# Graph attention with sorted prefix sums, then sliced-token attention

A Trainium2 kernel in Tile, and a series of changes to it. Each change is traced through the code, then its result is given.

For each batch element the kernel normalises 512 tokens, runs an MLP and graph-attention layers, then a softmax over slices, attention between slice tokens and an output product. `sorted_attention` ranks the tokens by key, scatters their rows into the DRAM tile `pile`, loads them back as `hs`, and builds suffix and prefix sums per 32-row block. `carry` adds the totals of the other blocks, the sums go to the DRAM tile `table`, and each token fetches one row of it at its `cuts` index. `Recorder` collects the instructions with their overlaps and slot needs, puts them in its own order and emits them. Tile then places the semaphores and hands out the slots of the SBUF and PSUM pools.

## The inputs

The reference program's inputs, by name, type and shape:

~~~text
x: float32 [32, 512, 256]
adj: int32 [512, 512]
L0_gnn_mlp1_w: float32 [256, 512]
L0_gnn_mlp1_b: float32 [512]
L0_gnn_mlp2_w: float32 [512, 256]
L0_gnn_mlp2_b: float32 [256]
L0_gnn_W_fc: float32 [512, 512]
L0_gnn_a_fc: float32 [1024, 1]
L0_gnn_W_hand: float32 [256, 256]
L0_gnn_a_hand: float32 [512, 1]
L0_ffn_W_fx: float32 [256, 512]
L0_ffn_b_fx: float32 [512]
L0_ffn_W_x: float32 [256, 512]
L0_ffn_b_x: float32 [512]
L0_ffn_W_slice: float32 [64, 64]
L0_ffn_b_slice: float32 [64]
L0_ffn_W_q: float32 [64, 64]
L0_ffn_W_k: float32 [64, 64]
L0_ffn_W_v: float32 [64, 64]
L0_ffn_W_out: float32 [512, 256]
L0_ffn_b_out: float32 [256]
L0_ffn_temperature: float32 [1, 8, 1, 1]
~~~

## The kernel

This version passes the check below. Parts that the changes do not touch are left out, as marked.

~~~python
from contextlib import ExitStack
import concourse.bass as bass
import concourse.tile as tile
from concourse import mybir
from concourse._compat import with_exitstack
from concourse.bass_types import dram_disjoint_views
F32 = mybir.dt.float32
I32 = mybir.dt.int32
BF16 = mybir.dt.bfloat16
AF = mybir.ActivationFunctionType
OP = mybir.AluOpType
AX = mybir.AxisListType
ENGINES = ("tensor", "vector", "scalar", "gpsimd", "sync")
TURNS = {
    "load": 319.6, "norm1": -404.4, "mlp1": -401, "h": -366.8, "factors": -359, "p": -366.2,
    "table": -315.7, "pv": -312.3, "o1": -732.1, "mlp2": -257, "h2": -531.8, "e": -286.8,
    "p2": -503.7, "pv2": -297, "norm2": -513.6, "w": -145.8, "sums": -134.2, "s1T": -348.5,
    "tokens": -199, "att": -307.6, "vo": -140.1, "gg": -92.4, "out": -450.2,
}
PERIOD, SPARE = 67.69, 0.01
HEAD = (
    (0, -3, 0, 517, -144, 3, -228, 223, -35, -57, -25, -80, -270, 241, 18, 0, -333, -173, -74,
     -130, 0, -465, 9),
    (583, 138, 380, -942, -595, -307, -409, -139, -214, 0, -462, 576, 98, -103, -288, 0, -521,
     0, -7, 14, -298, 2, 454),
    (0, 0, -363, 17, -33, -136, -316, 0, -191, -490, -16, -14, -228, 0, 0, 8, -161, -1, 0, -237,
     2, 2, 10),
)
TAIL = (
    (1, 443, 1402, -12, -56, -231, 13, -16, 0, 0, -11, -130, 0, -21, 47, 71, -5, 187, 31, 0,
     183, 3, 500),
    (199, 0, -1297, -1, 232, 0, 0, 240, -20, 34, -351, 50, -179, -164, 1045, 138, 0, 66, -44,
     -716, -49, -9, 68),
    (22, 40, 443, 0, -2, -126, 123, 858, 305, 106, -18, -104, 0, -15, -1, -104, 227, 0, -173, 0,
     0, 175, 7),
)
SAMPLE, SETUP = 8, 15.0
FLIPPED = ("xn", "u", "e", "o2", "w", "xn2")
P, Q = 128, 32
ALPHA = 0.2
SMALL, GAP = 1e-22, 1e-30
MASKED = -4.5e16
class Recorder:
    SIGNAL = 0.06
    DRAIN = 0.17
    ISSUE, BEGIN, LAND, BEHIND = 0.45, 2.2, 0.0, 3.6
    SWITCH = 0.1
    INDEXED = 1.5
    KEPT = 1
    AHEAD = 6
    def __init__(self, nc):
        self.nc, self.ops, self.logs, self.age, self.step = nc, [], {}, -1, ""
        self.joint, self.stand = False, {}
        for engine in ENGINES:
            setattr(self, engine, _Recording(self, engine))
    def _region(self, ap):
        if ap.space == bass.MemoryType.PSUM:
            return 0, P, 1
        if ap.space == bass.MemoryType.DRAM:
            parts, first, start, rest = 1, 0, ap.offset, ap.ap
        else:
            (pitch, parts), *rest = ap.ap
# ... lines 63 to 75 left out
    def take(self, engine, method, args, kwargs):
# ... lines 77 to 88 left out
        op.cost, op.lag = self._cost(op, outs[0], ins)
        before = {}
        for aps, writes in ((ins, False), (outs, True)):
            for ap in aps:
                if not hasattr(ap.tensor, "tag"):
# ... lines 94 to 99 left out
                for entry in log.entries:
# ... lines 101 to 104 left out
                    if (writes or owrites) and olo < hi and lo < ohi and obits & bits:
                        before[other.index] = other
                    if not (writes and lo <= olo and ohi <= hi and not obits & ~bits):
                        kept.append(entry)
# ... lines 109 to 114 left out
        def words(ap):
            return ap.size() // ap.ap[0][1]
# ... lines 117 to 174 left out
        def start_of(op):
            t = op.ready
            for log in op.logs:
                if log not in until:
                    kept = self.KEPT if log.bufs > self.KEPT and op.age > oldest and log.psum else 0
                    if len(slots[log.tag]) <= kept or turn[log.queue][0] is not log:
                        return None
                    t = max(t, min(slots[log.tag]))
            return t
# ... lines 184 to 267 left out
    def emit(self):
        for op in self.order():
            getattr(getattr(self.nc, op.engine), op.method)(*op.args, **op.kwargs)
class _Log:
    def __init__(self, ap, age):
        tensor = ap.tensor
        self.name, self.tag, self.bufs = tensor.name, tensor.tag, tensor.tag_meta.bufs
        self.psum = ap.space == bass.MemoryType.PSUM
        self.queue = self.tag, age if self.psum or self.tag.startswith(("stage", "u_", "m_")) else 0
        self.entries = []
class _Op:
    def __init__(self, engine, method, args, kwargs, age, step, index):
        self.engine, self.method, self.args, self.kwargs = engine, method, args, kwargs
        self.age, self.step, self.index = age, step, index
        self.logs, self.after, self.moving = [], [], 0.0
    def __lt__(self, other):
        return self.index < other.index
class _Recording:
    def __init__(self, recorder, engine):
        self._recorder, self._engine = recorder, engine
    def __getattr__(self, method):
        def take(*args, **kwargs):
            self._recorder.take(self._engine, method, args, kwargs)
        return take
# ... lines 292 to 318 left out
):
    B, N, D = x.shape
    HID = mlp1_w.shape[1]
    HH = HID // 2
    NT = N // P
    KD = D // P
    KH = HID // P
    HEADS = temperature.shape[1]
    G = W_slice.shape[1]
    C = W_slice.shape[0]
    INNER = HEADS * C
    NP = INNER // P
    assert G == C == 64 and HEADS * G == 512 and N == 512 and HID == 512 and D == 256
    nc = Recorder(tc.nc)
    sbuf = ctx.enter_context(tc.tile_pool(name="sbuf", bufs=1))
    psum = ctx.enter_context(tc.tile_pool(name="psum", bufs=1, space=bass.MemoryType.PSUM))
    dram = ctx.enter_context(tc.tile_pool(name="dram", bufs=1, space=bass.MemoryType.DRAM))
    def ts(i, n=P):
        return slice(i * n, (i + 1) * n)
    def new(name, shape, bufs=1, tag=None, dtype=F32):
        return sbuf.tile(list(shape), dtype, name=name, tag=tag or name, bufs=bufs)
    def mm_tile(shape):
        return psum.tile(shape, F32, tag="mm", name="mm", bufs=5)
    def tr_tile(shape):
        return psum.tile(shape, F32, tag="tr", name="tr", bufs=3)
    def sm_tile(shape):
        return tr_tile(shape)
    EDGES = (0, B - 1)
    def flip(src, dst):
        nc.vector.transpose(dst, src.rearrange("p (c i) -> p c i", i=Q))
    def by_dma(what, b):
        return what in FLIPPED and b not in EDGES
    def gather(what, stage, dst):
        blocks, width = stage.shape[1:]
        scr = dram.tile([blocks, Q, P // Q, width], F32, name="scr", tag=f"scr_{what}", bufs=2)
        for a in range(P // Q):
            nc.sync.dma_start(
                scr[:, :, a, :].rearrange("c r j -> r c j"), stage[ts(a, Q), :, :]
            )
        nc.sync.dma_start(
            dst, scr.rearrange("(k c) r a j -> (c r) k (a j)", c=P // Q)
        )
    def swapped(cols):
        return cols.rearrange("p (t a i) -> p a t i", t=NT, i=Q)
    def med(name, shape=(P, 4, 256)):
        return new(name, shape, bufs=2, tag="med")
    def row(name, shape=(P, 512), tag=None):
        return new(name, shape, bufs=2, tag=tag)
    def small(name, shape, dtype=F32):
        return new(name, shape, bufs=3, dtype=dtype)
    def bcast_dram(ap, n):
        return bass.AP(tensor=ap.tensor, offset=ap.offset, ap=[[0, P], [1, n]])
    xt = {}
    def load_x(b):
        if b < B:
            xt[b] = new("xt", [P, NT, D])
            rows = x[b].rearrange("(p t) d -> p t d", p=P)
            for t in range(0, NT, NT // 2 if b == 0 else NT):
                n = NT // 2 if b == 0 else NT
                nc.sync.dma_start(xt[b][:, t : t + n], rows[:, t : t + n])
    warm = new("warm", [P, 1])
    nc.vector.memset(warm, 0.0)
    nc.scalar.activation(warm, warm, AF.Exp)
    ident = new("ident", [P, P])
    nc.gpsimd.memset(ident, 0.0)
    nc.gpsimd.affine_select(
        out=ident, in_=ident, compare_op=OP.not_equal, fill=1.0, base=0,
        pattern=[[-1, P]], channel_multiplier=1,
    )
    load_x(0)
    w1 = new("w1", [P, KD, HID])
    nc.sync.dma_start(w1, mlp1_w.rearrange("(k p) f -> p k f", p=P))
    b1 = new("b1", [P, KH])
    nc.scalar.dma_start(b1, mlp1_b.rearrange("(m p) -> p m", p=P))
    wfc = new("wfc", [P, KH, 2, HH + 1])
    for s in range(2):
        nc.scalar.dma_start(
            wfc[:, :, s, :HH], W_fc[:, ts(s, HH)].rearrange("(k p) f -> p k f", p=P)
        )
    def logits(a, width):
        ab = med("ab", (P, 2, HID))
        nc.sync.dma_start(
            ab[:, :, :width],
            bass.AP(tensor=a.tensor, offset=a.offset, ap=[[0, P], [width, 2], [1, width]]),
        )
        for k in range(width // P):
            for s in range(2):
                scr = row("m")
                if width == HID:
                    w_k, wa = wfc[:, k, :, :HH], wfc[:, k, s, HH : HH + 1]
                    a_s = ab[:, s, :].rearrange("p (s f) -> p s f", s=2)
                    scr_k = scr.rearrange("p (s f) -> p s f", s=2)
# ... lines 411 to 413 left out
                nc.vector.scalar_tensor_tensor(
                    scr_k, w_k, 1.0, a_s, op0=OP.mult, op1=OP.mult, accum_out=wa
                )
    logits(a_fc, HID)
    nc.step = "setup"
    w2 = new("w2", [P, KH, D])
    nc.sync.dma_start(w2, mlp2_w.rearrange("(k p) f -> p k f", p=P))
    b2 = new("b2", [P, KD])
    nc.sync.dma_start(b2, mlp2_b.rearrange("(m p) -> p m", p=P))
    wh = new("wh", [P, KD, D + 2])
    nc.sync.dma_start(wh[:, :, :D], W_hand.rearrange("(k p) f -> p k f", p=P))
    logits(a_hand, D)
    wfx = new("wfx", [P, KD, INNER])
    nc.sync.dma_start(wfx, W_fx.rearrange("(k p) f -> p k f", p=P))
    def less_last(w, source, bias):
        last = row("m")
        nc.sync.dma_start(last, bcast_dram(source[D - 1], INNER))
        for k in range(KD):
            nc.vector.tensor_tensor(w[:, k, :], w[:, k, :], last, op=OP.subtract)
        nc.sync.dma_start(w[P - 1 : P, KD - 1, :], bias.rearrange("(p f) -> p f", p=1))
    less_last(wfx, W_fx, b_fx)
    bout = new("bout", [P, D])
    nc.sync.dma_start(bout, bcast_dram(b_out, D))
    nc.vector.tensor_scalar(bout, bout, 1.0 / HEADS, None, op0=OP.mult)
    before = new("before", [P, 2 * N - P])
    nc.gpsimd.memset(before, GAP)
    nc.gpsimd.affine_select(
        out=before, in_=before, compare_op=OP.is_gt, fill=0.0, base=N - P,
        pattern=[[-1, 2 * N - P]], channel_multiplier=1,
    )
    rows = new("rows", [P, P // Q])
    nc.gpsimd.memset(rows, 1.0)
    nc.gpsimd.affine_select(
        out=rows, in_=rows, compare_op=OP.is_ge, fill=0.0, base=0,
        pattern=[[-Q, P // Q]], channel_multiplier=1,
    )
    nc.gpsimd.affine_select(
# ... lines 451 to 453 left out
    tri = new("tri", [P, 2, Q])
    nc.gpsimd.memset(tri, 1.0)
    nc.gpsimd.affine_select(
        out=tri[:, 0], in_=tri[:, 0], compare_op=OP.is_ge, fill=0.0, base=0,
        pattern=[[-1, Q]], channel_multiplier=1,
    )
    nc.gpsimd.affine_select(
        out=tri[:, 1], in_=tri[:, 1], compare_op=OP.is_gt, fill=0.0, base=0,
        pattern=[[1, Q]], channel_multiplier=-1,
    )
    for r in range(1, P // Q):
        nc.sync.dma_start(tri[ts(r, Q)], tri[:Q])
    pick = new("pick", [P, P])
    for r in range(P // Q):
        nc.vector.tensor_copy(
            pick[:, ts(r, Q)].rearrange("p (c e) -> p c e", e=8),
            ident.rearrange("p (c k e) -> p c k e", c=4, e=8)[:, :, 0, :],
        )
    digits = new("digits", [P, 4])
    number = new("number", [P, 1], dtype=I32)
    nc.gpsimd.iota(number, pattern=[[0, 1]], base=0, channel_multiplier=1)
    left = new("left", [P, 1])
    nc.vector.tensor_copy(left, number)
    nc.vector.memset(digits, 0.0)
    for d, (unit, n) in enumerate(((Q, 4), (8, 4), (4, 2))):
        digit = digits[:, d : d + 1]
        for k in range(1, n):
            nc.vector.scalar_tensor_tensor(
                digit, left, float(k * unit), digit, op0=OP.is_ge, op1=OP.add
            )
        nc.vector.scalar_tensor_tensor(left, digit, -float(unit), left, op0=OP.mult, op1=OP.add)
    of_s, of_t = digits[:, 3:4], digits[:, 2:3]
    nc.vector.tensor_scalar(of_s, of_t, -1.0, 1.0, op0=OP.mult, op1=OP.add)
    nc.vector.tensor_tensor(left, left, digits[:, 0:1], op=OP.subtract)
    nc.vector.scalar_tensor_tensor(
        left, digits[:, 1:2], 4.0, left, op0=OP.mult, op1=OP.add
    )
    carry = new("carry", [P, 2, NT])
    for c in range(NT):
        for s, (op, of) in enumerate(((OP.is_gt, of_s), (OP.is_lt, of_t))):
            nc.vector.tensor_scalar(
                carry[:, s, c : c + 1], left, 4.0 * c, of, op0=op, op1=OP.mult
            )
    neg1 = new("neg1", [P, 1])
    nc.vector.memset(neg1, -1.0)
    mhalf = new("mhalf", [P, NT])
    nc.vector.memset(mhalf, -0.5)
    mbias = new("mbias", [P, NT, N], dtype=BF16)
    weff = new("weff", [P, KD, INNER])
    wvo = new("wvo", [P, NP, D])
    wqk = new("wqk", [P, P])
    adjt = new("adjt", [P, NT, N], tag="wT", dtype=I32)
    for t in range(NT):
        nc.sync.dma_start(
            adjt[ts(t, Q)], adj.rearrange("(a i t) j -> t i a j", t=NT, i=Q)[t]
        )
    for t in range(NT):
# ... lines 511 to 514 left out
        nc.vector.tensor_scalar(
            mbias[:, t, :], mbias[:, t, :], -1.0, -MASKED, op0=OP.add, op1=OP.mult
        )
    temp = new("temp", [P, HEADS])
    nc.sync.dma_start(temp, bcast_dram(temperature, HEADS))
    nc.vector.tensor_scalar(temp, temp, 0.1, 5.0, op0=OP.max, op1=OP.min)
    rtemp = new("rtemp", [P, HEADS])
# ... lines 522 to 525 left out
    def twice(src):
        t = setup[:, next(free), :]
        nc.vector.memset(t, 0.0)
        for s in range(2):
            nc.sync.dma_start(t[ts(s, C), ts(s, C)], src)
        return t
    def twice_transposed(src):
        pt = tr_tile([P, P])
        nc.tensor.transpose(pt, twice(src), ident)
        tT = setup[:, next(free), :]
        nc.scalar.copy(tT, pt)
        return tT
    ws2 = twice(W_slice)
    wx = new("wx", [P, KD, INNER], tag="med", bufs=2)
    nc.sync.dma_start(wx, W_x.rearrange("(k p) f -> p k f", p=P))
    less_last(wx, W_x, b_x)
    bsl = new("bsl", [P, G], tag="lw")
    nc.gpsimd.memset(bsl, 0.0)
    nc.sync.dma_start(bsl[P - 1 : P], b_slice.rearrange("(p f) -> p f", p=1))
    for k in range(KD):
        pt = tr_tile([P, INNER])
        for p in range(NP):
            nc.tensor.transpose(pt[:, ts(p)], wx[:, k, ts(p)], ident)
        wxT = row("u")
        nc.scalar.copy(wxT, pt)
        pw = mm_tile([P, INNER])
        for p in range(NP):
            nc.tensor.matmul(pw[:, ts(p)], wxT[:, ts(p)], ws2, start=True, stop=True)
        weff3 = weff[:, k, :].rearrange("p (h g) -> p h g", g=G)
        pw3 = pw.rearrange("p (h g) -> p h g", g=G)
        if k < KD - 1:
            nc.vector.tensor_tensor(weff3, pw3, rtemp_b, op=OP.mult)
            continue
        nc.vector.tensor_tensor(
            weff3, pw3, bsl[:, None, :].to_broadcast([P, HEADS, G]), op=OP.add
        )
        nc.vector.tensor_tensor(weff3, weff3, rtemp_b, op=OP.mult)
    wqT = twice_transposed(W_q)
    wkT = twice_transposed(W_k)
    pw = mm_tile([P, P])
    nc.tensor.matmul(pw, wqT, wkT, start=True, stop=True)
    nc.vector.tensor_copy(wqk, pw)
    wo = new("wo", [P, NP, D], tag="med", bufs=2)
    for a in range(2):
        for s in range(2):
            nc.sync.dma_start(
                wo[ts(a, C), s::2, :],
                W_out.rearrange("(b a s c) f -> a s c b f", a=2, s=2, c=C)[a, s],
            )
    wv2T = twice_transposed(W_v)
    for p in range(NP):
        pv = mm_tile([P, D])
        nc.tensor.matmul(pv, wv2T, wo[:, p, :], start=True, stop=True)
        nc.vector.tensor_copy(wvo[:, p, :], pv)
    def layernorm(src, dst, name, width=D):
        st = new(name + "_st", [P, NT, tc.nc.vector.BN_STATS_DIM], bufs=2)
        mv = small(name + "_mv", [P, NT, tc.nc.vector.BN_AGGR_DIM])
        for t in range(NT):
            nc.vector.bn_stats(st[:, t, :], src[:, t, :])
        for t in range(NT):
            nc.vector.bn_aggr(mv[:, t, :], st[:, t, :])
        rstd = small(name + "_rstd", [P, NT])
        nc.gpsimd.tensor_scalar(rstd, mv[:, :, 1], 1e-5, None, op0=OP.add)
        nc.gpsimd.tensor_tensor(rstd, rstd, mhalf, op=OP.pow)
        for t in range(NT):
            nc.vector.tensor_scalar(
                dst[:, t, :width], src[:, t, :width], mv[:, t, 0:1], rstd[:, t : t + 1],
                op0=OP.subtract, op1=OP.mult,
            )
    def transpose_features(what, b, src, dst, swap):
        if by_dma(what, b):
            stage = new(what + "_stage", [P, D // Q, P], tag="stage4")
# ... lines 598 to 601 left out
        for k in range(KD):
            pt = tr_tile([P, N])
            for t in range(NT):
                nc.tensor.transpose(pt[:, ts(t)], src[:, t, ts(k)], ident)
            if swap:
                nc.scalar.copy(dst[:, k, :].rearrange("p (a t i) -> p a t i", t=NT, i=Q), swapped(pt))
            else:
                nc.scalar.copy(dst[:, k, :], pt)
    def elu_elu(parts, m, u):
        (v0, rd0, cols0), (v1, rd1, cols1) = parts
        nc.vector.tensor_scalar(u[:, cols0], v0, rd0, None, op0=OP.mult)
        nc.scalar.activation(u[:, cols1], v1, AF.Copy, scale=rd1)
        nc.vector.tensor_scalar(m, u, 0.0, None, op0=OP.min)
        nc.scalar.activation(m, m, AF.Exp)
        nc.scalar.activation(m, m, AF.Exp, bias=neg1)
        nc.vector.scalar_tensor_tensor(u, m, -1.0, u, op0=OP.add, op1=OP.max)
    TB = 3
    def weights(ex, f2, f2m):
        nc.vector.tensor_scalar(ex[:, 0], f2, f2m, None, op0=OP.subtract)
        nc.vector.tensor_scalar(ex[:, 1], f2, f2m, ALPHA, op0=OP.subtract, op1=OP.mult)
        nc.scalar.activation(ex, ex, AF.Exp)
    def tall(name, shape):
        return new(name, shape, bufs=TB, tag="tb")
    def sorted_attention(b, h, f1, f2, f2m, beta, o0T):
        W = HID + 1
        halves = (slice(0, HH + 1), slice(HH + 1, W))
        key = small("key", [P, NT])
        nc.vector.scalar_tensor_tensor(key, f2, -1.0, f2, op0=OP.mult, op1=OP.max)
        nc.vector.scalar_tensor_tensor(key, key, SMALL, f2, op0=OP.is_ge, op1=OP.mult)
        pt = tr_tile([P, N])
        for i in range(NT):
            nc.tensor.transpose(pt[:, ts(i)], key[:, i : i + 1].to_broadcast([P, P]), ident)
        keys = row("keys", tag="m")
        nc.scalar.copy(keys, pt)
        rank, above = small("rank", [P, NT]), small("above", [P, NT])
        for t in range(NT):
            at = N - P - t * P
            nc.vector.scalar_tensor_tensor(
                row("less", tag="m"), keys, key[:, t : t + 1], before[:, at : at + N],
                op0=OP.subtract, op1=OP.is_lt, accum_out=rank[:, t : t + 1],
            )
        ranks, cuts = small("ranks", [P, NT], I32), small("cuts", [P, NT], I32)
        nc.vector.tensor_copy(ranks, rank)
        for t in range(NT):
            nc.scalar.activation(
                row("more", tag="u"), keys, AF.Sign, bias=f1[:, t : t + 1],
                accum_out=above[:, t : t + 1],
            )
        nc.vector.tensor_scalar(above, above, -0.5, N / 2.0, op0=OP.mult, op1=OP.add)
        nc.vector.tensor_scalar(cuts, above, N - 1.0, 0.0, op0=OP.min, op1=OP.max)
        swap = small("swap", [P, 2, NT], I32)
        nc.vector.tensor_scalar(swap[:, 0], cuts, 7, None, op0=OP.logical_shift_right)
        nc.vector.tensor_scalar(
            swap[:, 1], cuts, 5, 3, op0=OP.logical_shift_right, op1=OP.bitwise_and
        )
        nc.vector.tensor_tensor(swap[:, 0], swap[:, 1], swap[:, 0], op=OP.subtract)
        nc.vector.scalar_tensor_tensor(
            cuts, swap[:, 0], P - Q, cuts, op0=OP.mult, op1=OP.add
        )
        low = small("low", [P, NT])
        nc.vector.tensor_scalar(low, f1, f2m, 0.0, op0=OP.add, op1=OP.max)
        nc.scalar.activation(low, low, AF.Exp, scale=-beta)
        nc.vector.memset(f1, 1.0)
        pile = dram.tile([N, W + 1], F32, name="pile", tag=f"pile{b}", bufs=1)
        for t, view in enumerate(dram_disjoint_views(pile, NT)):
            nc.stand[view.tensor.name] = pile[ts(t)]
            nc.gpsimd.indirect_dma_start(
                out=view, out_offset=bass.IndirectOffsetOnAxis(ap=ranks[:, t : t + 1], axis=0),
                in_=h[:, t].rearrange("p s f -> p (s f)"), in_offset=None,
            )
        hs = new("hs", [P, NT, W + 1])
        nc.sync.dma_start(hs, pile.rearrange("(c p) f -> p c f", p=P))
        nc.step = "p"
        ex = small("ex", [P, 2, NT])
        weights(ex, hs[:, :, W], f2m)
        lw = new("lw", [P, 2, NT, Q])
        gw = new("gw", [P, NT, 4, 2, P // Q])
        for s in range(2):
            nc.vector.tensor_tensor(
                lw[:, s], tri[:, s, None, :].to_broadcast([P, NT, Q]),
                ex[:, s, :, None].to_broadcast([P, NT, Q]), op=OP.mult,
            )
            nc.vector.tensor_tensor(
                gw[:, :, :, s, :], rows[:, None, None, :].to_broadcast([P, NT, 4, P // Q]),
                ex[:, s, :, None, None].to_broadcast([P, NT, 4, P // Q]), op=OP.mult,
            )
        sums = tall("sums", [P, W])
        for cols in halves:
            pm = mm_tile([P, HH + 1])[:, : cols.stop - cols.start]
            nc.joint = True
            for c in range(NT):
                nc.tensor.matmul(
                    pm[ts(c, Q)], gw[:, c].rearrange("p k s r -> p (k s r)"), hs[:, c, cols],
                    start=True, stop=True,
                )
            nc.joint = False
            nc.scalar.copy(sums[:, cols], pm)
        totals = new("totals", [P, W])
        for cols in halves:
            pm = mm_tile([P, HH + 1])[:, : cols.stop - cols.start]
            nc.tensor.matmul(pm, pick, sums[:, cols], start=True, stop=True)
            nc.scalar.copy(totals[:, cols], pm)
        nc.step = "table"
        table = dram.tile([N, 2 * W], F32, name="table", tag=f"table{b}", bufs=1)
        for cols in halves:
            for s in range(2):
                n = cols.stop - cols.start
                pms = [mm_tile([P, HH + 1])[:, :n] for r in range(P // Q)]
                nc.joint = True
                for r, pm in enumerate(pms):
                    for c in range(NT):
                        nc.tensor.matmul(
                            pm[ts(c, Q)], lw[ts(r, Q), s, c, :], hs[ts(r, Q), c, cols],
                            start=True, stop=False,
                        )
                for r, pm in enumerate(pms):
                    for c in range(NT):
                        nc.tensor.matmul(
                            pm[ts(c, Q)], carry[ts(r, Q), s, c : c + 1].to_broadcast([Q, Q]),
                            totals[ts(r, Q), cols], start=False, stop=True,
                        )
                nc.joint = False
                tb = tall("tb", [P, NT, n])
                for r, pm in enumerate(pms):
                    nc.scalar.copy(tb[:, r, :], pm)
                at = s * W + cols.start
                nc.sync.dma_start(table[:, at : at + n].rearrange("(r p) f -> p r f", p=P), tb)
        nc.step = "pv"
        o1T = new("o1T", [P, KH, N])
        stage = new("u_stage", [P, HID // Q, P], bufs=2, tag="stage")
        for i in range(NT):
            v = tall("v", [P, 2 * W])
            nc.gpsimd.indirect_dma_start(
                out=v, out_offset=None, in_=table,
                in_offset=bass.IndirectOffsetOnAxis(ap=cuts[:, i : i + 1], axis=0),
            )
            nc.vector.scalar_tensor_tensor(
                v[:, :W], v[:, W:], low[:, i : i + 1], v[:, :W], op0=OP.mult, op1=OP.add
            )
            rd = small("rd", [P, 1])
            nc.vector.reciprocal(rd, v[:, HH : HH + 1])
            u, m = row("u"), row("m")
            elu_elu([(v[:, :HH], rd, ts(0, HH)), (v[:, HH + 1 : W], rd, ts(1, HH))], m, u)
            flip(u, stage[:, :, ts(i, Q)])
        nc.step = "o1"
        gather("u", stage, o1T)
        for m in range(KH):
            o1 = o1T[:, m, :].rearrange("p (t a i) -> p t a i", t=NT, i=Q)
            nc.vector.tensor_tensor(o1, o1, swapped(o0T[:, m, :]), op=OP.add)
        return o1T
    def front(b):
        nc.step = "load"
        if b:
            load_x(b)
        nc.step = "norm1"
        xn = new("xn", [P, NT, D])
        layernorm(xt[b], xn, "ln1")
        xnT = new("xnT", [P, KD, N])
        transpose_features("xn", b, xn, xnT, True)
        nc.step = "mlp1"
        o0T = new("o0T", [P, KH, N], bufs=2)
        for m in range(KH):
            pm = mm_tile([P, N])
# ... lines 765 to 923 left out
    def back(b, x1):
# ... lines 925 to 929 left out
        if by_dma("xn2", b):
            raw = new("xn2_raw", [P, KD, N], tag="o2T")
            transpose_features("xn2", b, xn, raw, True)
            for k in range(KD):
                nc.scalar.copy(
                    xnT[:, k, :].rearrange("p (t a i) -> p t a i", t=NT, i=Q), swapped(raw[:, k, :])
                )
        else:
            transpose_features("xn2", b, xn, xnT, False)
        nc.step = "w"
        w = new("w", [P, NT, INNER], tag="o0T" if b == B - 1 else None, bufs=1 + (b == B - 1))
        wT = new("wT", [P, NP, N], tag="o1T" if b == B - 1 else None)
        if by_dma("w", b):
            stage_w = new("w_stage", [P, INNER // Q, P], bufs=2, tag="stage")
        for t in range(NT):
            pm = mm_tile([P, INNER])
            for k in range(KD):
                nc.tensor.matmul(
# ... lines 948 to 951 left out
            pm3 = pm.rearrange("p (h g) -> p h g", g=G)
            mx = small("mx", [P, HEADS])
            nc.vector.tensor_reduce(mx, pm3, axis=AX.X, op=OP.max)
            nc.vector.tensor_tensor(
                w3, pm3, mx[:, :, None].to_broadcast([P, HEADS, G]), op=OP.subtract
            )
            nc.scalar.activation(wt, wt, AF.Exp)
            rs = small("rs", [P, HEADS])
            nc.vector.tensor_reduce(rs, w3, axis=AX.X, op=OP.add)
            nc.vector.reciprocal(rs, rs)
            nc.vector.tensor_tensor(
                w3, w3, rs[:, :, None].to_broadcast([P, HEADS, G]), op=OP.mult
            )
            if by_dma("w", b):
                flip(wt, stage_w[:, :, ts(t, Q)])
                continue
            pt = tr_tile([P, NP, P])
            for p in range(NP):
                nc.tensor.transpose(pt[:, p, :], w[:, t, ts(p)], ident)
            nc.scalar.copy(wT[:, :, ts(t)], pt)
        nc.step = "sums"
        s1T = med("s1T", (P, KD, INNER))
        for k in reversed(range(KD)):
            pm = mm_tile([P, INNER])
            for t in range(NT):
                nc.tensor.matmul(
                    pm, xn[:, t, ts(k)], w[:, t, :], start=(t == 0), stop=(t == NT - 1)
                )
            nc.scalar.copy(s1T[:, k, :], pm)
        if by_dma("w", b):
            raw = new("w_raw", [P, NP, N], tag="w")
            gather("w", stage_w, raw)
            for p in range(NP):
                nc.scalar.copy(
                    wT[:, p, :].rearrange("p (t a i) -> p t a i", t=NT, i=Q), swapped(raw[:, p, :])
                )
        nc.step = "s1T"
        line = dram.tile([NP, 2, G], F32, name="line", tag="line", bufs=2)
        nc.sync.dma_start(
            line.rearrange("(o p) s g -> o (p s g)", o=1), s1T[P - 1 : P, KD - 1, :]
        )
        rn = new("rn", [P, NP, G], tag="mean")
        for s in range(2):
            nc.sync.dma_start(
                rn[ts(s, C)],
                bass.AP(
                    tensor=line.tensor, offset=line.offset + s * G,
                    ap=[[0, C], [2 * G, NP], [1, G]],
                ),
            )
        nc.vector.tensor_scalar(rn, rn, 1e-5, None, op0=OP.add)
        nc.vector.reciprocal(rn, rn)
        nc.step = "tokens"
        nc.joint = True
        pm = mm_tile([P, 2, 2, G])
        for p in range(NP):
            for k in range(KD):
                for s in range(2):
                    nc.tensor.matmul(
                        pm[ts(s, C), p % 2, p // 2, :], wfx[:, k, ts(2 * p + s, C)],
                        s1T[:, k, ts(2 * p + s, G)],
                        start=(k == 0), stop=(k == KD - 1),
                    )
        nc.joint = False
        tok = new("tok", [P, 2, 2, G])
        nc.vector.tensor_tensor(
            tok, pm, rn.rearrange("c (p d) g -> c d p g", d=2), op=OP.mult
        )
        pq = mm_tile([P, 2, 2, G])
        nc.tensor.matmul(pq, wqk, tok, start=True, stop=True)
        q = new("q", [P, 2, 2, G])
        nc.scalar.copy(q, pq)
        def quarters(dst, left, right):
            nc.joint = True
            for j in range(2):
                for r in range(2):
                    for c in range(2):
                        nc.tensor.matmul(
                            dst(r, c, j), left(r, c, j), right(r, c, j), start=True, stop=True
                        )
            nc.joint = False
        psc = [sm_tile([P, 2, G]) for s in range(2)]
        quarters(
            lambda s, a, d: psc[s][ts(a, G), d, :],
            lambda s, a, d: q[ts(s, C), a, d, :],
            lambda s, a, d: tok[ts(s, C), a, d, :],
        )
        nc.step = "att"
        amax = small("amax", [P, 2, 2])
        sc = new("sc2", [P, 2, 2, G])
        for s in range(2):
            nc.vector.tensor_reduce(amax[:, s], psc[s], axis=AX.X, op=OP.max)
            nc.vector.tensor_tensor(
                sc[:, s], psc[s], amax[:, s, :, None].to_broadcast([P, 2, G]), op=OP.subtract
            )
        nc.scalar.activation(sc, sc, AF.Exp, scale=C ** -0.5)
        ra = small("ra", [P, 2, 2])
        nc.vector.tensor_reduce(ra, sc, axis=AX.X, op=OP.add)
        nc.vector.reciprocal(ra, ra)
        nc.vector.tensor_tensor(
            sc, sc, ra[:, :, :, None].to_broadcast([P, 2, 2, G]), op=OP.mult
        )
        nc.step = "vo"
        pt = tr_tile([P, 2, P])
        for a in range(2):
            nc.tensor.transpose(pt[:, a, :], tok[:, a], ident)
        tokT = new("tokT", [P, 2, P])
        nc.scalar.copy(tokT, pt)
        pt = tr_tile([P, 2, P])
        for s in range(2):
            nc.tensor.transpose(pt[:, s, :], sc[:, s], ident)
        attT = new("attT", [P, 2, P], tag="sc2")
        nc.scalar.copy(attT, pt)
        pa = [mm_tile([P, 2, G]) for d in range(2)]
        quarters(
            lambda d, a, s: pa[d][ts(a, C), s, :],
            lambda d, a, s: tokT[ts(d, G), a, ts(s, C)],
            lambda d, a, s: attT[ts(d, G), s, ts(a, G)],
        )
        mean = new("mean", [P, 2, 2, G])
        nc.vector.tensor_copy(mean[:, 0], pa[0])
        nc.scalar.copy(mean[:, 1], pa[1])
        nc.step = "gg"
        gg = med("gg")
        pg = [mm_tile([P, 2, D]) for a in range(2)]
        quarters(
            lambda a, s, d: pg[a][ts(s, G), d, :],
            lambda a, s, d: mean[ts(a, C), d, s, :],
            lambda a, s, d: wvo[ts(a, C), 2 * d + s, :],
        )
# ... lines 1082 to 1112 left out
_INS = [
# ... lines 1114 to 1136 left out
_OUTS = [((32, 512, 256), "float32")]
def kernel(**inputs):
# ... lines 1139 to 1145 left out
    for name in _INS:
        a = _np.ascontiguousarray(inputs[name])
        arrays[f"in_{name}_dram"] = a
        args.append(
            nc.dram_tensor(
# ... lines 1151 to 1153 left out
    for i, (shape, dtype) in enumerate(_OUTS):
        dt = _mybir.dt.from_np(_np.dtype(dtype))
        args.append(nc.dram_tensor(f"out_{i}_dram", shape, dt, kind="ExternalOutput").ap())
# ... lines 1157 to 1162 left out
~~~

## The check

Each version is built for the chip and then run in the instruction-level simulator with its race detector on. The run must end, and the outputs must be finite and agree with the reference within bounds. A version can fail by a data race (a PSUM bank conflict among them), a semaphore race, a deadlock, NaN or inf, wrong values, a read of memory that it has not written, or a refusal by the build. The simulator fills memory that was never written with NaN and refuses most reads of bytes that still belong to an earlier tile. Tile gives a tile its slot at its first write; tiles of one tag take their slots in the order in which the code first writes them, while other ready work may be reordered; a deadlock over slots is found when the kernel is built.

## Change 1, to the kernel above

~~~diff
--- before.py
+++ after.py
@@ -47,7 +47,7 @@
     SWITCH = 0.1
     INDEXED = 1.5
     KEPT = 1
-    AHEAD = 6
+    AHEAD = 4
     def __init__(self, nc):
         self.nc, self.ops, self.logs, self.age, self.step = nc, [], {}, -1, ""
         self.joint, self.stand = False, {}
@@ -463,12 +463,6 @@
     )
     for r in range(1, P // Q):
         nc.sync.dma_start(tri[ts(r, Q)], tri[:Q])
-    pick = new("pick", [P, P])
-    for r in range(P // Q):
-        nc.vector.tensor_copy(
-            pick[:, ts(r, Q)].rearrange("p (c e) -> p c e", e=8),
-            ident.rearrange("p (c k e) -> p c k e", c=4, e=8)[:, :, 0, :],
-        )
     digits = new("digits", [P, 4])
     number = new("number", [P, 1], dtype=I32)
     nc.gpsimd.iota(number, pattern=[[0, 1]], base=0, channel_multiplier=1)
@@ -539,7 +533,7 @@
     wx = new("wx", [P, KD, INNER], tag="med", bufs=2)
     nc.sync.dma_start(wx, W_x.rearrange("(k p) f -> p k f", p=P))
     less_last(wx, W_x, b_x)
-    bsl = new("bsl", [P, G], tag="lw")
+    bsl = new("bsl", [P, G])
     nc.gpsimd.memset(bsl, 0.0)
     nc.sync.dma_start(bsl[P - 1 : P], b_slice.rearrange("(p f) -> p f", p=1))
     for k in range(KD):
@@ -696,11 +690,12 @@
                 )
             nc.joint = False
             nc.scalar.copy(sums[:, cols], pm)
+        total = dram.tile([Q, W], F32, name="total", tag=f"total{b}", bufs=1)
+        for c in range(NT):
+            nc.sync.dma_start(total[ts(c, 8)], sums[c * Q : c * Q + 8])
         totals = new("totals", [P, W])
-        for cols in halves:
-            pm = mm_tile([P, HH + 1])[:, : cols.stop - cols.start]
-            nc.tensor.matmul(pm, pick, sums[:, cols], start=True, stop=True)
-            nc.scalar.copy(totals[:, cols], pm)
+        for r in range(P // Q):
+            nc.sync.dma_start(totals[ts(r, Q)], total)
         nc.step = "table"
         table = dram.tile([N, 2 * W], F32, name="table", tag=f"table{b}", bufs=1)
         for cols in halves:
~~~

The change replaces the `pick` matmul that filled `totals` with DMAs through a DRAM tile `total`, gives `bsl` its own tag, and lowers `AHEAD` to 4. Two things are to be checked: whether the rows of `sums` reach each quadrant of `totals` in the order that `carry` indexes, and whether the emission order under `AHEAD = 4` lets every tile, `sums` in tag `tb` included, get its slot.

The `gw` matmuls write column c to `sums` rows 32c to 32c+31, numbered 8k + 4s + r by `"p k s r -> p (k s r)"`. `gw` is broadcast over the four k, so rows 32c to 32c+7 hold every sum of column c. `total[ts(c, 8)]` takes these rows and fills all 32 rows over 513 columns, and each `totals[ts(r, Q)]` copies all 32. Row 32r + 8c + 4s + r' is then column c, series s, quadrant r', which is how `digits` splits the partition by 32, 8 and 4. Each load of `total` overlaps all four stores, so it follows them.

`start_of` lets a first write through only while `len(slots[log.tag])` exceeds `kept`, and `AHEAD` is no term of that test. `sums` holds one of the three `tb` slots. Its last readers, the four stores, need no `tb` slot, and the `tb` tiles come after `totals`, so the chain runs one way. In space, `pick` frees 512 bytes per partition and `bsl` takes 256, while `lw` keeps its 1024.

Verdict: it passes the check.

Result: the version passed the check.

## Change 2, to the kernel above

~~~diff
--- before.py
+++ after.py
@@ -670,7 +670,8 @@
                 in_=h[:, t].rearrange("p s f -> p (s f)"), in_offset=None,
             )
         hs = new("hs", [P, NT, W + 1])
-        nc.sync.dma_start(hs, pile.rearrange("(c p) f -> p c f", p=P))
+        for r in range(P // Q):
+            nc.sync.dma_start(hs[ts(r, Q)], pile[ts(r)].rearrange("(c i) f -> i c f", i=Q))
         nc.step = "p"
         ex = small("ex", [P, 2, NT])
         weights(ex, hs[:, :, W], f2m)
~~~

The change loads `hs` with four DMAs, one per quadrant, so that quadrant `r` holds the 128 consecutive rows `pile[ts(r)]` in place of rows strided across `pile`. Two things are to be checked: whether `carry` sums exactly the blocks before or after each block in the order that `hs` now holds, and whether `cuts`, after the `swap` arithmetic, names the `table` row of its sorted position.

`hs` row 32r+i, column c now holds `pile` row 128r+32c+i, so the blocks run in the order 4r+c. `carry` still compares 4c'+r'-r with `4.0 * c`, which is the order 4c+r: it counts block r=3, c=0 (positions 384 to 415) as lying before block r=0, c=1 (32 to 63). `table` row 128r+32c+i is now the sorted position itself, yet `swap` still adds 96(c-r) and turns position 32 into row 128. Both give wrong sums, but both act only after `hs` is loaded.

The load itself fails first. Scatter t writes rows chosen by `ranks[:, t : t + 1]`, anywhere from 0 to 511, while `nc.stand[view.tensor.name] = pile[ts(t)]` registers it as rows 128t to 128t+127. The test `obits & bits` therefore ties load r to scatter r alone. A load of 128 sorted rows may need rows from all four scatters, and that test does not hold it for the other three. `pile` is a new tile for each batch, so the missing rows were never written and the load reads NaN.

Verdict: it produces NaN or inf.

Result: the version produced NaN or inf.

~~~text
NonfiniteError: pile_308 has 31354 nan elements, 47.65625%
~~~

## Change 3, on top of change 1

~~~diff
--- before.py
+++ after.py
@@ -12,27 +12,27 @@
 AX = mybir.AxisListType
 ENGINES = ("tensor", "vector", "scalar", "gpsimd", "sync")
 TURNS = {
-    "load": 319.6, "norm1": -404.4, "mlp1": -401, "h": -366.8, "factors": -359, "p": -366.2,
-    "table": -315.7, "pv": -312.3, "o1": -732.1, "mlp2": -257, "h2": -531.8, "e": -286.8,
-    "p2": -503.7, "pv2": -297, "norm2": -513.6, "w": -145.8, "sums": -134.2, "s1T": -348.5,
-    "tokens": -199, "att": -307.6, "vo": -140.1, "gg": -92.4, "out": -450.2,
+    "load": -742.6, "norm1": -217.3, "mlp1": 743.3, "h": 847.3, "factors": 855.6, "p": 885,
+    "table": 895, "pv": 910, "o1": 925, "mlp2": 936, "h2": 962, "e": 970, "p2": 590, "pv2": 1012,
+    "norm2": 1050, "w": 1070, "sums": 1076, "s1T": 1084, "tokens": 1155, "att": 78.2,
+    "vo": 523.7, "gg": 243.7, "out": 1168,
 }
-PERIOD, SPARE = 67.69, 0.01
+PERIOD, SPARE = 91.72, 0.01
 HEAD = (
-    (0, -3, 0, 517, -144, 3, -228, 223, -35, -57, -25, -80, -270, 241, 18, 0, -333, -173, -74,
-     -130, 0, -465, 9),
-    (583, 138, 380, -942, -595, -307, -409, -139, -214, 0, -462, 576, 98, -103, -288, 0, -521,
-     0, -7, 14, -298, 2, 454),
-    (0, 0, -363, 17, -33, -136, -316, 0, -191, -490, -16, -14, -228, 0, 0, 8, -161, -1, 0, -237,
-     2, 2, 10),
+    (243, -394, 14, 0, 2, 2, 0, 38, -6, -57, -26, -306, -182, 126, -448, -107, 24, -145, -19,
+     984, -3, -394, 7),
+    (-86, 191, -245, 43, 3, -49, 0, 0, 187, -87, -24, 282, -45, 0, -140, -297, 924, -29, 7, 0,
+     21, -410, -757),
+    (0, -12, 458, 33, 0, 23, 0, -538, 0, -933, -32, 0, 724, -118, -26, -35, 487, -576, -1224,
+     125, 0, -2, -1),
 )
 TAIL = (
-    (1, 443, 1402, -12, -56, -231, 13, -16, 0, 0, -11, -130, 0, -21, 47, 71, -5, 187, 31, 0,
-     183, 3, 500),
-    (199, 0, -1297, -1, 232, 0, 0, 240, -20, 34, -351, 50, -179, -164, 1045, 138, 0, 66, -44,
-     -716, -49, -9, 68),
-    (22, 40, 443, 0, -2, -126, 123, 858, 305, 106, -18, -104, 0, -15, -1, -104, 227, 0, -173, 0,
-     0, 175, 7),
+    (9, -189, 0, 1, 0, 710, 0, -45, -103, -26, -185, -41, 0, 510, -99, 6, 0, -90, 581, 0, 15,
+     209, 0),
+    (108, -81, 0, 1, -49, 31, 0, -115, 202, -383, 0, 0, 6, 17, -64, 590, 1127, 26, -44, -68, 9,
+     -11, 325),
+    (207, 9, 610, 12, -3, 56, 0, 140, -80, -21, 0, -139, -238, 66, 676, 2, -3, -3, 134, 14, 0,
+     68, -217),
 )
 SAMPLE, SETUP = 8, 15.0
 FLIPPED = ("xn", "u", "e", "o2", "w", "xn2")
@@ -435,7 +435,7 @@
     bout = new("bout", [P, D])
     nc.sync.dma_start(bout, bcast_dram(b_out, D))
     nc.vector.tensor_scalar(bout, bout, 1.0 / HEADS, None, op0=OP.mult)
-    before = new("before", [P, 2 * N - P])
+    before = new("before", [P, 2 * N - P], dtype=BF16)
     nc.gpsimd.memset(before, GAP)
     nc.gpsimd.affine_select(
         out=before, in_=before, compare_op=OP.is_gt, fill=0.0, base=N - P,
@@ -478,15 +478,13 @@
         nc.vector.scalar_tensor_tensor(left, digit, -float(unit), left, op0=OP.mult, op1=OP.add)
     of_s, of_t = digits[:, 3:4], digits[:, 2:3]
     nc.vector.tensor_scalar(of_s, of_t, -1.0, 1.0, op0=OP.mult, op1=OP.add)
-    nc.vector.tensor_tensor(left, left, digits[:, 0:1], op=OP.subtract)
-    nc.vector.scalar_tensor_tensor(
-        left, digits[:, 1:2], 4.0, left, op0=OP.mult, op1=OP.add
-    )
+    nc.vector.tensor_scalar(left, left, digits[:, 0:1], 4.0, op0=OP.subtract, op1=OP.mult)
+    nc.vector.tensor_tensor(left, left, digits[:, 1:2], op=OP.add)
     carry = new("carry", [P, 2, NT])
     for c in range(NT):
         for s, (op, of) in enumerate(((OP.is_gt, of_s), (OP.is_lt, of_t))):
             nc.vector.tensor_scalar(
-                carry[:, s, c : c + 1], left, 4.0 * c, of, op0=op, op1=OP.mult
+                carry[:, s, c : c + 1], left, float(c), of, op0=op, op1=OP.mult
             )
     neg1 = new("neg1", [P, 1])
     nc.vector.memset(neg1, -1.0)
@@ -572,7 +570,7 @@
         nc.tensor.matmul(pv, wv2T, wo[:, p, :], start=True, stop=True)
         nc.vector.tensor_copy(wvo[:, p, :], pv)
     def layernorm(src, dst, name, width=D):
-        st = new(name + "_st", [P, NT, tc.nc.vector.BN_STATS_DIM], bufs=2)
+        st = small(name + "_st", [P, NT, tc.nc.vector.BN_STATS_DIM])
         mv = small(name + "_mv", [P, NT, tc.nc.vector.BN_AGGR_DIM])
         for t in range(NT):
             nc.vector.bn_stats(st[:, t, :], src[:, t, :])
@@ -643,15 +641,6 @@
             )
         nc.vector.tensor_scalar(above, above, -0.5, N / 2.0, op0=OP.mult, op1=OP.add)
         nc.vector.tensor_scalar(cuts, above, N - 1.0, 0.0, op0=OP.min, op1=OP.max)
-        swap = small("swap", [P, 2, NT], I32)
-        nc.vector.tensor_scalar(swap[:, 0], cuts, 7, None, op0=OP.logical_shift_right)
-        nc.vector.tensor_scalar(
-            swap[:, 1], cuts, 5, 3, op0=OP.logical_shift_right, op1=OP.bitwise_and
-        )
-        nc.vector.tensor_tensor(swap[:, 0], swap[:, 1], swap[:, 0], op=OP.subtract)
-        nc.vector.scalar_tensor_tensor(
-            cuts, swap[:, 0], P - Q, cuts, op0=OP.mult, op1=OP.add
-        )
         low = small("low", [P, NT])
         nc.vector.tensor_scalar(low, f1, f2m, 0.0, op0=OP.add, op1=OP.max)
         nc.scalar.activation(low, low, AF.Exp, scale=-beta)
@@ -664,7 +653,8 @@
                 in_=h[:, t].rearrange("p s f -> p (s f)"), in_offset=None,
             )
         hs = new("hs", [P, NT, W + 1])
-        nc.sync.dma_start(hs, pile.rearrange("(c p) f -> p c f", p=P))
+        for r in range(P // Q):
+            nc.sync.dma_start(hs[ts(r, Q)], pile[ts(r)].rearrange("(c i) f -> i c f", i=Q))
         nc.step = "p"
         ex = small("ex", [P, 2, NT])
         weights(ex, hs[:, :, W], f2m)
@@ -985,7 +975,7 @@
         nc.sync.dma_start(
             line.rearrange("(o p) s g -> o (p s g)", o=1), s1T[P - 1 : P, KD - 1, :]
         )
-        rn = new("rn", [P, NP, G], tag="mean")
+        rn = new("rn", [P, NP, G])
         for s in range(2):
             nc.sync.dma_start(
                 rn[ts(s, C)],
~~~

The change loads `hs` by quadrant, rewrites the `carry` arithmetic, removes `swap`, makes `before` BF16, gives `rn` its own tag and `layernorm`'s `st` three buffers, and replaces the scheduling constants. Two things are to be checked: whether `hs`, `carry`, the rows of `table` and the unswapped `cuts` all follow one block order, and whether `before` in BF16 still breaks ties so that `ranks` are distinct.

`hs` block (r, c) holds sorted positions 128r+32c onward, order 4r+c. The new `left` is 4(r'-r)+c', and comparing it with `float(c)` orders 4r'+c' against 4r+c. `tb[:, r, :]` lands in `table` rows 128r+32c+i, so unswapped `cuts` name their own row. One block order holds throughout.

`key` is zero wherever its size is under `SMALL`, so two unequal keys differ by at least one fp32 step at 1e-22, about 6.3e-30. BF16 has fp32's exponent range and moves `GAP` from 1e-30 by less than one percent. Equal keys differ by 0, below `GAP` only for earlier tokens, so `ranks` stay distinct.

The fault is in the ordering of the loads. Each scatter spreads its 128 rows over all of `pile` by rank, but `nc.stand[view.tensor.name] = pile[ts(t)]` stands it for 128 rows only. `pile[ts(r)]` overlaps one such range, so the recorder ties load r to scatter r and to none of the other three that also write its rows. `pile{b}` has no earlier contents; rows not yet scattered are read as NaN.

Verdict: it produces NaN or inf.

Result: the version produced NaN or inf.

~~~text
NonfiniteError: pile_306 has 33924 nan elements, 51.5625%
~~~

## Change 4, on top of change 1

This one passes the check and is taken as given; a later change starts from it.

~~~diff
--- before.py
+++ after.py
@@ -12,27 +12,27 @@
 AX = mybir.AxisListType
 ENGINES = ("tensor", "vector", "scalar", "gpsimd", "sync")
 TURNS = {
-    "load": 319.6, "norm1": -404.4, "mlp1": -401, "h": -366.8, "factors": -359, "p": -366.2,
-    "table": -315.7, "pv": -312.3, "o1": -732.1, "mlp2": -257, "h2": -531.8, "e": -286.8,
-    "p2": -503.7, "pv2": -297, "norm2": -513.6, "w": -145.8, "sums": -134.2, "s1T": -348.5,
-    "tokens": -199, "att": -307.6, "vo": -140.1, "gg": -92.4, "out": -450.2,
+    "load": -742.6, "norm1": -217.3, "mlp1": 743.3, "h": 847.3, "factors": 855.6, "p": 885,
+    "table": 895, "pv": 910, "o1": 925, "mlp2": 936, "h2": 962, "e": 970, "p2": 590, "pv2": 1012,
+    "norm2": 1050, "w": 1070, "sums": 1076, "s1T": 1084, "tokens": 1155, "att": 78.2,
+    "vo": 523.7, "gg": 243.7, "out": 1168,
 }
-PERIOD, SPARE = 67.69, 0.01
+PERIOD, SPARE = 91.72, 0.01
 HEAD = (
-    (0, -3, 0, 517, -144, 3, -228, 223, -35, -57, -25, -80, -270, 241, 18, 0, -333, -173, -74,
-     -130, 0, -465, 9),
-    (583, 138, 380, -942, -595, -307, -409, -139, -214, 0, -462, 576, 98, -103, -288, 0, -521,
-     0, -7, 14, -298, 2, 454),
-    (0, 0, -363, 17, -33, -136, -316, 0, -191, -490, -16, -14, -228, 0, 0, 8, -161, -1, 0, -237,
-     2, 2, 10),
+    (243, -394, 14, 0, 2, 2, 0, 38, -6, -57, -26, -306, -182, 126, -448, -107, 24, -145, -19,
+     984, -3, -394, 7),
+    (-86, 191, -245, 43, 3, -49, 0, 0, 187, -87, -24, 282, -45, 0, -140, -297, 924, -29, 7, 0,
+     21, -410, -757),
+    (0, -12, 458, 33, 0, 23, 0, -538, 0, -933, -32, 0, 724, -118, -26, -35, 487, -576, -1224,
+     125, 0, -2, -1),
 )
 TAIL = (
-    (1, 443, 1402, -12, -56, -231, 13, -16, 0, 0, -11, -130, 0, -21, 47, 71, -5, 187, 31, 0,
-     183, 3, 500),
-    (199, 0, -1297, -1, 232, 0, 0, 240, -20, 34, -351, 50, -179, -164, 1045, 138, 0, 66, -44,
-     -716, -49, -9, 68),
-    (22, 40, 443, 0, -2, -126, 123, 858, 305, 106, -18, -104, 0, -15, -1, -104, 227, 0, -173, 0,
-     0, 175, 7),
+    (9, -189, 0, 1, 0, 710, 0, -45, -103, -26, -185, -41, 0, 510, -99, 6, 0, -90, 581, 0, 15,
+     209, 0),
+    (108, -81, 0, 1, -49, 31, 0, -115, 202, -383, 0, 0, 6, 17, -64, 590, 1127, 26, -44, -68, 9,
+     -11, 325),
+    (207, 9, 610, 12, -3, 56, 0, 140, -80, -21, 0, -139, -238, 66, 676, 2, -3, -3, 134, 14, 0,
+     68, -217),
 )
 SAMPLE, SETUP = 8, 15.0
 FLIPPED = ("xn", "u", "e", "o2", "w", "xn2")
@@ -572,7 +572,7 @@
         nc.tensor.matmul(pv, wv2T, wo[:, p, :], start=True, stop=True)
         nc.vector.tensor_copy(wvo[:, p, :], pv)
     def layernorm(src, dst, name, width=D):
-        st = new(name + "_st", [P, NT, tc.nc.vector.BN_STATS_DIM], bufs=2)
+        st = small(name + "_st", [P, NT, tc.nc.vector.BN_STATS_DIM])
         mv = small(name + "_mv", [P, NT, tc.nc.vector.BN_AGGR_DIM])
         for t in range(NT):
             nc.vector.bn_stats(st[:, t, :], src[:, t, :])
~~~

## Change 5, to the kernel above

~~~diff
--- before.py
+++ after.py
@@ -1008,15 +1008,14 @@
             for k in range(KD):
                 for s in range(2):
                     nc.tensor.matmul(
-                        pm[ts(s, C), p % 2, p // 2, :], wfx[:, k, ts(2 * p + s, C)],
-                        s1T[:, k, ts(2 * p + s, G)],
+                        pm[ts(s, C), p % 2, p // 2, :].rearrange("c (a i) -> c a i", i=Q),
+                        wfx[:, k, ts(2 * p + s, C)],
+                        s1T[:, k, :].rearrange("p (a n i) -> p n a i", n=NP, i=Q)[:, p, ts(s, 2)],
                         start=(k == 0), stop=(k == KD - 1),
                     )
         nc.joint = False
         tok = new("tok", [P, 2, 2, G])
-        nc.vector.tensor_tensor(
-            tok, pm, rn.rearrange("c (p d) g -> c d p g", d=2), op=OP.mult
-        )
+        nc.vector.tensor_copy(tok, pm)
         pq = mm_tile([P, 2, 2, G])
         nc.tensor.matmul(pq, wqk, tok, start=True, stop=True)
         q = new("q", [P, 2, 2, G])
~~~

The change makes the `tokens` matmuls read `s1T` through a rearranged column view and fills `tok` by a plain copy of `pm` in place of a multiply by `rn`. Two things are to be checked: whether the columns of `s1T` selected for `p` and `s` are those of head `2 * p + s`, and whether `tok` carries the normalisation that its readers need.

`w` is laid out by `"p (h g) -> p h g"`, so head h owns columns 64h to 64h+63, and the `sums` matmuls keep that order in `s1T`. The new view `"p (a n i) -> p n a i"` with n=4 and i=32 puts index (n, a, i) at column 128a+32n+i. For p=0, s=0 it takes columns 0 to 31 and 128 to 159: half of head 0 and half of head 2. The two runs always lie 128 columns apart, so no pair (p, s) gets its 64 columns, while `wfx[:, k, ts(2 * p + s, C)]` still belongs to head 2p+s.

`rn` is the reciprocal, per head and group, of the `s1T` row that `wfx` pairs with the bias, the summed weight. Each token's weights add to 1 over 64 groups, so 512 tokens give an average sum of 8. `tok` now keeps sums, and the scores multiply `q`, made from `tok`, by `tok`: about 64 times too large before `AF.Exp`, which no later factor undoes. The column fault enters first, in `pm`; both reach the output as wrong values.

Verdict: it gives wrong values.

Result: the version gave wrong values.

~~~text
output 0 (32, 512, 256): relative error 1.618e+01 (under 2e-2 is asked for); farthest at (13, 7, 177): 142.49014282226562 for 1.0529102087020874
~~~

## Change 6, on top of change 4

~~~diff
--- before.py
+++ after.py
@@ -478,15 +478,13 @@
         nc.vector.scalar_tensor_tensor(left, digit, -float(unit), left, op0=OP.mult, op1=OP.add)
     of_s, of_t = digits[:, 3:4], digits[:, 2:3]
     nc.vector.tensor_scalar(of_s, of_t, -1.0, 1.0, op0=OP.mult, op1=OP.add)
-    nc.vector.tensor_tensor(left, left, digits[:, 0:1], op=OP.subtract)
-    nc.vector.scalar_tensor_tensor(
-        left, digits[:, 1:2], 4.0, left, op0=OP.mult, op1=OP.add
-    )
+    nc.vector.tensor_scalar(left, left, digits[:, 0:1], 4.0, op0=OP.subtract, op1=OP.mult)
+    nc.vector.tensor_tensor(left, left, digits[:, 1:2], op=OP.add)
     carry = new("carry", [P, 2, NT])
     for c in range(NT):
         for s, (op, of) in enumerate(((OP.is_gt, of_s), (OP.is_lt, of_t))):
             nc.vector.tensor_scalar(
-                carry[:, s, c : c + 1], left, 4.0 * c, of, op0=op, op1=OP.mult
+                carry[:, s, c : c + 1], left, float(c), of, op0=op, op1=OP.mult
             )
     neg1 = new("neg1", [P, 1])
     nc.vector.memset(neg1, -1.0)
@@ -664,7 +662,8 @@
                 in_=h[:, t].rearrange("p s f -> p (s f)"), in_offset=None,
             )
         hs = new("hs", [P, NT, W + 1])
-        nc.sync.dma_start(hs, pile.rearrange("(c p) f -> p c f", p=P))
+        for r in range(P // Q):
+            nc.sync.dma_start(hs[ts(r, Q)], pile[ts(r)].rearrange("(c i) f -> i c f", i=Q))
         nc.step = "p"
         ex = small("ex", [P, 2, NT])
         weights(ex, hs[:, :, W], f2m)
~~~

The change loads `hs` with one DMA per quadrant from consecutive rows of `pile`, and rewrites the `left` and `carry` arithmetic to compare against `float(c)`. Two things are to be checked: whether the new `carry` selects exactly the blocks before or after each block in the order `hs` holds, and whether `cuts`, as the indirect DMA reads it, names the `table` row of its sorted position.

The new `left` is 4(r'-r)+c', and `float(c)` on the other side compares 4r'+c' with 4r+c. `hs` row 32r+i, column c is `pile` row 128r+32c+i, the same block order, so `carry` picks the right blocks. `table` row 128r+32c+i is then the sorted position. `swap` is still there, however: position 32 has 0 from bit 7 up and 1 in bits 5 and 6, so `cuts` gains 96 and names row 128. That is a fault, but it acts only when `table` is gathered, long after `hs` is read.

The earlier fault is the load. Four scatters on gpsimd each write 128 rows of `pile` at `ranks[:, t : t + 1]`, so any 128 consecutive rows may come from all four. The recorder is told `nc.stand[view.tensor.name] = pile[ts(t)]`, and its overlap test then gives the sync load of `pile[ts(r)]` one predecessor among them, scatter r. Loads are emitted free of the other three. `pile` is a new tile for each batch, so a row still missing is unwritten DRAM, and the load reads NaN.

Verdict: it produces NaN or inf.

Result: the version produced NaN or inf.

~~~text
NonfiniteError: pile_307 has 33924 nan elements, 51.5625%
~~~
